# Attention-plus-MLP block kernel: bank for the first output-projection tile, staging of the early fc2 weight sets, and order of prefetches, Vector and Pool work around the hand-over between the two phases

A Trainium2 kernel in raw Bass, reviewed for correctness before it was run.

## The reference

~~~python
import numpy as np
import jax
import jax.numpy as jnp
def _softmax(x, axis=-1):
    return jax.nn.softmax(x, axis=axis)
def _gelu(x):
    return jax.nn.gelu(x, approximate=True)
def _silu(x):
    return jax.nn.silu(x)
def _sigmoid(x):
    return jax.nn.sigmoid(x)
def _layernorm(x, axis=-1, eps=1e-05):
    m = jnp.mean(x, axis=axis, keepdims=True)
    v = jnp.var(x, axis=axis, keepdims=True)
    return (x - m) / jnp.sqrt(v + eps)
def _scatter_add(tgt, idx, src, axis=0):
    return tgt.at[idx].add(src)
def _segment_sum(src, seg, n):
    return jax.ops.segment_sum(src, seg, n)
kernel_name = 'mk_xattn_seq_d1_seqx_r2_fdf5a8'
def setup_inputs(seed: int=0):
    np.random.seed(seed)
    _w = jnp.asarray
    def _rec_inputs():
        import jax
        import jax.numpy as jnp
        _rk = jax.random.key(seed)
        x = -0.0002928 + 1 * jax.random.normal(jax.random.fold_in(_rk, 1), (2, 2048, 512), jnp.float32)
        _lenS = 2048 - jax.random.randint(jax.random.fold_in(_rk, 7), (2,), 0, max(1, 2048 // 4) + 1, jnp.int32)
        _lenS2 = 77 - jax.random.randint(jax.random.fold_in(_rk, 8), (2,), 0, max(1, 77 // 4) + 1, jnp.int32)
        _ctx_1024P = jax.random.normal(jax.random.fold_in(_rk, 11), (2, 16, 512), jnp.float32)
        _ctx_1024c = jax.random.dirichlet(jax.random.fold_in(_rk, 511), 0.3 * jnp.ones((16,), jnp.float32), (2, 77))
        _ctx_1024t = jnp.einsum('bsk,bkd->bsd', _ctx_1024c, _ctx_1024P)
        _ctx_1024t = _ctx_1024t * jax.lax.rsqrt(jnp.mean(jnp.square(_ctx_1024t)) + 1e-12) * 0.953939
        ctx_1024 = -1.39393e-06 + 0.999914 * (_ctx_1024t + 0.3 * jax.random.normal(jax.random.fold_in(_rk, 611), (2, 77, 512), jnp.float32))
        _validS = jnp.arange(2048)[None, :] < _lenS[:, None]
        _validS2 = jnp.arange(77)[None, :] < _lenS2[:, None]
        _causal = jnp.tril(jnp.ones((2048, 2048), dtype=bool))
        mask_BxSxS2_bk0 = jnp.logical_not(jnp.broadcast_to(_validS2[:, None, :], (2, 2048, 77)))
        return (x, ctx_1024, mask_BxSxS2_bk0)
    x, ctx_1024, mask_BxSxS2_bk0 = _rec_inputs()
    def _L0_xattn_setup():
        import jax, jax.numpy as jnp
        import numpy as np
        EPS = 1e-05
        def layer_norm(x, w, b):
            mu = jnp.mean(x, axis=-1, keepdims=True)
            var = jnp.var(x, axis=-1, keepdims=True)
            return (x - mu) * jax.lax.rsqrt(var + EPS) * w + b
        key = jax.random.key(seed)
        ks = jax.random.split(key, 12)
        B, N, M, C = (2, 1024, 1024, 512)
        H = 16
        hid = 4 * C
        s = lambda d: 1.0 / np.sqrt(d)
        return {'x': jax.random.normal(ks[0], (B, N, C), jnp.float32), 'context': jax.random.normal(ks[1], (B, M, C), jnp.float32), 'xa_mask': jax.random.bernoulli(ks[2], 0.1, (B, N, M)), 'qn_w': jnp.ones((C,), jnp.float32), 'qn_b': jnp.zeros((C,), jnp.float32), 'cn_w': jnp.ones((C,), jnp.float32), 'cn_b': jnp.zeros((C,), jnp.float32), 'n2_w': jnp.ones((C,), jnp.float32), 'n2_b': jnp.zeros((C,), jnp.float32), 'q_w': jax.random.normal(ks[3], (C, C), jnp.float32) * s(C), 'kv_w': jax.random.normal(ks[4], (C, 2 * C), jnp.float32) * s(C), 'proj_w': jax.random.normal(ks[5], (C, C), jnp.float32) * s(C), 'proj_b': jnp.zeros((C,), jnp.float32), 'fc1_w': jax.random.normal(ks[6], (C, hid), jnp.float32) * s(C), 'fc1_b': jnp.zeros((hid,), jnp.float32), 'fc2_w': jax.random.normal(ks[7], (hid, C), jnp.float32) * s(hid), 'fc2_b': jnp.zeros((C,), jnp.float32)}
    _L0_xattn_all = _L0_xattn_setup()
    _L0_xattn_in = {k: v for k, v in _L0_xattn_all.items() if k in ('qn_w', 'qn_b', 'cn_w', 'cn_b', 'n2_w', 'n2_b', 'q_w', 'kv_w', 'proj_w', 'proj_b', 'fc1_w', 'fc1_b', 'fc2_w', 'fc2_b')}
    del _L0_xattn_all
    return {'x': x, 'ctx_1024': ctx_1024, 'mask_BxSxS2_bk0': mask_BxSxS2_bk0, 'L0_xattn_qn_w': _L0_xattn_in['qn_w'], 'L0_xattn_qn_b': _L0_xattn_in['qn_b'], 'L0_xattn_cn_w': _L0_xattn_in['cn_w'], 'L0_xattn_cn_b': _L0_xattn_in['cn_b'], 'L0_xattn_n2_w': _L0_xattn_in['n2_w'], 'L0_xattn_n2_b': _L0_xattn_in['n2_b'], 'L0_xattn_q_w': _L0_xattn_in['q_w'], 'L0_xattn_kv_w': _L0_xattn_in['kv_w'], 'L0_xattn_proj_w': _L0_xattn_in['proj_w'], 'L0_xattn_proj_b': _L0_xattn_in['proj_b'], 'L0_xattn_fc1_w': _L0_xattn_in['fc1_w'], 'L0_xattn_fc1_b': _L0_xattn_in['fc1_b'], 'L0_xattn_fc2_w': _L0_xattn_in['fc2_w'], 'L0_xattn_fc2_b': _L0_xattn_in['fc2_b']}
def reference(x, ctx_1024, mask_BxSxS2_bk0, L0_xattn_qn_w, L0_xattn_qn_b, L0_xattn_cn_w, L0_xattn_cn_b, L0_xattn_n2_w, L0_xattn_n2_b, L0_xattn_q_w, L0_xattn_kv_w, L0_xattn_proj_w, L0_xattn_proj_b, L0_xattn_fc1_w, L0_xattn_fc1_b, L0_xattn_fc2_w, L0_xattn_fc2_b):
    import jax
    import jax.numpy as jnp
    def _L0_xattn_ref(x, context, xa_mask, qn_w, qn_b, cn_w, cn_b, n2_w, n2_b, q_w, kv_w, proj_w, proj_b, fc1_w, fc1_b, fc2_w, fc2_b):
        import jax, jax.numpy as jnp
        import numpy as np
        EPS = 1e-05
        def layer_norm(x, w, b):
            mu = jnp.mean(x, axis=-1, keepdims=True)
            var = jnp.var(x, axis=-1, keepdims=True)
            return (x - mu) * jax.lax.rsqrt(var + EPS) * w + b
        B, N, C = x.shape
        M = context.shape[1]
        H = 16
        D = C // H
        scale = D ** (-0.5)
        xq = layer_norm(x, qn_w, qn_b)
        ctx = layer_norm(context, cn_w, cn_b)
        q = (xq @ q_w).reshape(B, N, H, D)
        kv = (ctx @ kv_w).reshape(B, M, 2, H, D)
        k, v = (kv[:, :, 0], kv[:, :, 1])
        attn = jnp.einsum('bnhd,bmhd->bhnm', q, k) * scale
        neg = -jnp.finfo(attn.dtype).max
        attn = jnp.where(xa_mask[:, None, :, :], neg, attn)
        attn = jax.nn.softmax(attn, axis=-1)
        out = jnp.einsum('bhnm,bmhd->bnhd', attn, v).reshape(B, N, C)
        out = out @ proj_w + proj_b
        x = x + out
        h = layer_norm(x, n2_w, n2_b)
        h = jax.nn.gelu(h @ fc1_w + fc1_b, approximate=False) @ fc2_w + fc2_b
        return x + h
    x = _L0_xattn_ref(x, ctx_1024, mask_BxSxS2_bk0, L0_xattn_qn_w, L0_xattn_qn_b, L0_xattn_cn_w, L0_xattn_cn_b, L0_xattn_n2_w, L0_xattn_n2_b, L0_xattn_q_w, L0_xattn_kv_w, L0_xattn_proj_w, L0_xattn_proj_b, L0_xattn_fc1_w, L0_xattn_fc1_b, L0_xattn_fc2_w, L0_xattn_fc2_b)
    return x
_drawn_inputs = setup_inputs
def setup_inputs(seed=0):
    import zlib
    import numpy as np
    out = dict(_drawn_inputs(seed))
    spreads = {'L0_xattn_qn_w': (1.0, 0.2),
     'L0_xattn_qn_b': (0.0, 0.401),
     'L0_xattn_cn_w': (1.0, 0.2),
     'L0_xattn_cn_b': (0.0, 0.1),
     'L0_xattn_n2_w': (1.0, 0.2),
     'L0_xattn_n2_b': (0.0, 0.1),
     'L0_xattn_proj_b': (0.0, 0.1),
     'L0_xattn_fc1_b': (0.0, 0.1),
     'L0_xattn_fc2_b': (0.0, 0.1)}
    factors = {}
    for name, (base, spread) in spreads.items():
        noise = np.random.default_rng([zlib.crc32(name.encode()), seed]).standard_normal(out[name].shape)
        drawn = base * np.exp(spread * noise) if base else spread * noise
        out[name] = jnp.asarray(drawn.astype(out[name].dtype))
    for name, factor in factors.items():
        out[name] = (out[name] * factor).astype(out[name].dtype)
    return out
~~~

## The kernel before

This version passed the check below.

Parts that the change does not touch are left out, as marked.

~~~python
import concourse.bass as bass
from concourse import mybir
F32 = mybir.dt.float32
F32R = mybir.dt.float32r
U8 = mybir.dt.uint8
ALU = mybir.AluOpType
ACT = mybir.ActivationFunctionType
AX = mybir.AxisListType
P = 128
EPS = 1e-5
FLT_MAX = 3.4028234663852886e38
HI, LO = 0, 1
PRODUCTS = ((HI, HI), (LO, HI), (HI, LO))
class Unit:
    def __init__(self, q, u):
        self.q, self.u = q, u
    def plus(self, d):
        return Unit(self.q + (self.u + d) // 2, (self.u + d) % 2)
    def slot(self):
        return (self.q % 2) * 2 + self.u
class Count:
    def __init__(self, nc, name, per, start=0):
        self.sem, self.per, self.start = nc.alloc_semaphore(name), per, start
# ... lines 24 to 30 left out
class Tally:
    def __init__(self, nc, name, per):
        self.sem, self.per = nc.alloc_semaphore(name), per
# ... lines 34 to 38 left out
def build_block(nc, x, ctx, mask, qn_w, qn_b, cn_w, cn_b, n2_w, n2_b, q_w, kv_w, proj_w, proj_b,
                fc1_w, fc1_b, fc2_w, fc2_b, out):
    B, N, C = x.shape
    M = ctx.shape[1]
    HID = fc1_w.shape[1]
    H = 16
    D = C // H
    SCALE = D ** -0.5
    KT = C // P
    HG = P // D
    GM = HG * M
    UT = 2
    UN = UT * P
    NU = B * N // UN
    START = [min(i * P, 2 * GM - P) for i in range(-(-2 * GM // P))]
    CHUNKS = [[i for i, r in enumerate(START) if r < GM], [i for i, r in enumerate(START) if r + P > GM]]
    NEW = [CHUNKS[0], [i for i in CHUNKS[1] if i not in CHUNKS[0]]]
    NC = len(CHUNKS[0])
    NP = 2 * NC + len(NEW[1])
    assert len(CHUNKS[1]) == NC and NEW[1] == list(range(NC, len(START))) and KT == 4
    SB = 512
    TB = 2 * SB
    BT = TB // P
    NB = B * N // TB
    JT = HID // P
    SETS = JT // 2
# ... lines 65 to 67 left out
    x2_dram = nc.dram_tensor("x2_scratch", [B * N, C], F32, kind="Internal").ap()
# ... lines 69 to 73 left out
    w1_scr = nc.dram_tensor("w1_scratch", [SETS, P, 7 * 4 * P], F32, kind="Internal").ap()
    w2_scr = nc.dram_tensor("w2_scratch", [SETS, P, 4 * C], F32, kind="Internal").ap()
# ... lines 76 to 101 left out
    PT = [at(f"PT{s}", [P, NP, UN], F32R) for s in "hl"]
# ... lines 103 to 161 left out
    bank = [nc.alloc_psum_tensor(f"bank{i}", [P, 512], F32) for i in range(8)]
    bA, bS, bT, bV = bank[0:2], bank[2:4], bank[4:6], bank[6:8]
    bY, bX = bank[6:8], bank[4]
    def sem(name):
        return nc.alloc_semaphore(name)
# ... lines 167 to 241 left out
    LOOP = (0, NU - 4 - BT)
    assert LOOP[1] % 2 == 0 and NORM2[LOOP[1]] == 0
    def pipeline(eng, step):
# ... lines 245 to 247 left out
        units(*LOOP, eng, lambda k: step(k, back=True, scores=True, front=True, norm=True))
        for n in range(LOOP[1], NU):
            step(static(n), back=True, scores=n + 1 < NU, front=n + 2 < NU, norm=n + 3 < NU,
                 norm2=NORM2.get(n), held=NORM2.get(n - 1), tail=n - (NU - 3) if n >= NU - 5 else None)
    def blocks(eng, block):
        block(0, -1, first=True)
        with eng.Fori(0, NB - 2) as i:
            block(i + 1, i)
        block(NB - 1, NB - 2, last=True)
    TILES = {1: (0, 1), 2: (2,), 3: (3, 4), 4: (5,), 5: (6, 7)}
    C_S4, C_S3, C_S2, C_S1, C_A11, C_A12, C_A22 = range(7)
    GROUPS = ((slice(C_A11, C_A22), w1raw[:, 0, :, :]), (slice(C_A22, 7), w1raw[:, 1, 1:2, :]),
              (slice(C_S1, C_A11), sums[:, C_S1:C_A11, :]), (slice(0, C_S1), sums[:, 0:C_S1, :]))
    FIRST, SECOND = slice(0, SB), slice(SB, TB)
    B11, B12, B21, B22 = raw[:, 0:2, FIRST], raw[:, 0:2, SECOND], raw[:, 2:4, FIRST], raw[:, 2:4, SECOND]
    T3 = B12
    HOPS = (B11, B21, T1[:, :, :], T2[:, :, :], T3, B22, T4[:, :, :])
    HOP_T = (None, None, 0, 2, 1, None, 3)
    M1, M2, M5, M6, M7, M3, M4 = range(7)
    MULS = ((C_A11, bank[0]), (C_A12, bank[1]), (C_S1, bank[2]), (C_S2, bank[3]), (C_S3, bank[5]), (C_S4, bank[0]),
            (C_A22, bank[1]))
    C11, U2, U3, U4, C12, C22, C21 = range(7)
    ADDS = ((0, M2, 1), (1, M6, 1), (2, M7, 1), (1, M5, 1), (1, M3, 1), (3, M5, 2), (2, M4, 2))
    GS = ((0, C11, 0, FIRST), (1, C12, 0, SECOND), (3, C22, 1, SECOND), (2, C21, 1, FIRST))
    def y_of(b, s, n):
        return T2[:, 0, :] if isinstance(b, int) and b == 0 and s == 0 and n == 3 else ybuf[n][:, :]
    def w2_in(s):
        return T1 if s == 0 else w2raw
    def bias2(b):
        return T2[:, 1, :] if isinstance(b, int) and b == 0 else fc2b[:, :]
    def w1_slot(s):
        return (s + 1) % 2
    def load_count(block, s):
        return (block - 1) * (16 * SETS // 2) + 16 * (s // 2 + 1)
    PLACES = []
    for odd in range(2):
        for n, i in enumerate(CHUNKS[odd]):
            for h in range(HG):
                head0, own0 = odd * GM + h * M, START[i - 1] + P if i else 0
                r0, r1 = max(head0, own0), min(head0 + M, START[i] + P)
                if r0 < r1:
                    PLACES.append((odd, n, h, r0, r1))
    def s_bank(i, prep):
        return bS[i % 2] if prep is None else (bS + bT)[i % 4]
    def slot(g_, i):
        return (g_ // 2 * len(START) + i) % NP
    def new_slots(g_):
        i, n = slot(g_, NEW[g_ % 2][0]), len(NEW[g_ % 2])
        assert i + n <= NP
        return slice(i, i + n), n
    last_unit = static(NU - 1)
    last_even = static(NU - 2)
    def key_block(part, h2, h):
        v = kbd[part][h * D:(h + 1) * D, :, 2 * h2:2 * h2 + 2, h * M:(h + 1) * M]
        return v.rearrange("p b g m -> p g b m")
    def key_psum(h2, h):
        return bank[4 + h2][h * D:(h + 1) * D, 0:2 * B * M].rearrange("p (g b m) -> p g b m", g=2, b=B)
# ... lines 305 to 307 left out
    def sync_program(sp):
# ... lines 309 to 343 left out
        def step(k, more=True):
            v_res.wait(sp, k, UT - 1)
            sp.dma_start(x2_units[k.u][:, bass.ds(k.q, 1), :, :],
                         xr[:, bass.ds(k.slot(), 1), :, :]).then_inc(d_x2st, 16)
            if more:
                sp.wait_ge(d_x2st, k.q * 32 + (k.u * 16 + 16))
                load_x(k.plus(4))
                load_mask(k.plus(4))
        def load_h(block, t):
            t_hT.wait(sp, block, t - 2)
            sp.dma_start(hring[t % 2][:, :].unsqueeze(1),
                         x2_tiles[:, bass.ds(block, 1), t, :]).then_inc(d_h[t % 2], 16)
        def load_w1raw(s):
            if s > 0:
                v_w1.wait(sp, 0, 4 * s - 3)
                p_sum.wait(sp, 0, 4 * s - 1)
            for half in range(2):
                sp.dma_start(w1raw[:, half, :, :].rearrange("p a (k n) -> p (a k) n", n=P),
                             fc1_v[s + half * SETS]).then_inc(d_w1raw, 16)
        def load_w2raw(s):
            if s == 0:
                v_hop.wait(sp, 0, 2)
                p_T.wait(sp, 0, 2)
            elif s == 1:
                sp.wait_ge(d_x2st, 16 * NU)
            else:
                p_w2.wait(sp, 0, s - 1)
            for half in range(2):
                sp.dma_start(w2_in(s)[:, half, :], fc2_v[s + half * SETS]).then_inc(d_w2raw, 16)
        def store_w1(s):
            v_w1.wait(sp, 0, 4 * s + 3)
            sp.dma_start(w1_scr[s], f32(w1r[:, w1_slot(s), :, :, :]).rearrange("p c d n -> p (c d n)")).then_inc(
                d_w1st[w1_slot(s)], 16)
        def store_w2(s):
            p_w2.wait(sp, 0, s)
            sp.dma_start(w2_scr[s], f32(w2r[:, s % 2, :, :, :]).rearrange("p j d n -> p (j d n)")).then_inc(d_w2st[s % 2], 16)
        def load_w1(block, s):
# ... lines 381 to 386 left out
        def load_acc(block, t):
            sp.dma_start(acc[t][:, :].unsqueeze(1), x2_tiles[:, bass.ds(block, 1), t, :]).then_inc(d_acc[t], 16)
        def store_out(block, t):
            v_acc.wait(sp, block, BT * (SETS - 1) + t)
            sp.dma_start(out_tiles[:, bass.ds(block, 1), t, :], acc[t][:, :].unsqueeze(1)).then_inc(d_out[t], 16)
        def load_fc2b(b):
            sp.dma_start(bias2(b), fc2_b.rearrange("(a c) -> a c", a=1).to_broadcast([P, C])).then_inc(d_fc2b, 16)
        units(0, 2, sp, step)
        load_w1raw(0)
        for n in range(2, NU - 1):
            if 0 <= n - LOOP[1] + 1 < BT:
                load_h(0, n - LOOP[1] + 1)
            step(static(n), more=n + 4 < NU)
        load_w1raw(1)
        load_w2raw(0)
        v_hop.wait(sp, 0, 3)
        p_T.wait(sp, 0, 3)
        load_fc2b(0)
        store_w1(0)
        t_proj.wait(sp, last_unit, UT - 1)
        p_projb.wait(sp, last_unit, UT - 1)
        for t in range(BT):
            load_acc(0, t)
        step(last_unit, more=False)
        def block(b, before, first=False, last=False):
            for s in range(SETS):
                if first and s == 0:
                    load_w1raw(2)
                    load_w2raw(1)
                    load_fc2b(1)
                    store_w1(1)
                if not last and s == 0:
                    load_h(b + 1, 0)
                    load_h(b + 1, 1)
                if not first and s == 0:
                    for t in range(BT + 2):
                        if t < BT:
                            store_out(before, t)
                        if t >= 2:
                            sp.wait_ge(d_out[t - 2], b * 16)
                            load_acc(b, t - 2)
                    load_w1(b, 2)
                if first:
                    if 0 < s < SETS - 1:
# ... lines 431 to 433 left out
                    store_w2(s)
                if not last:
                    for t in TILES.get(s, ()):
                        if t + 2 < BT:
                            load_h(b + 1, t + 2)
                if first:
                    if 0 < s < SETS - 1:
                        store_w1(s + 1)
                    if s == SETS - 2:
                        for i in range(2):
# ... lines 444 to 462 left out
    def gpsimd_program(pool):
# ... lines 464 to 472 left out
        def may_negate(n):
            pool.wait_ge(d_mask[n.u], n.q * 16 + 16)
            v_scores.wait(pool, n.plus(-2), UT * KT - 1)
        def negative(n):
            pool.tensor_scalar(negm[:, n.u, :, :], mask_in[:, n.u, :, :], -FLT_MAX, 1.0, ALU.mult,
                               ALU.mult).then_inc(p_neg.sem, 1)
        def step(k, back=False, scores=False, front=False, norm=False, prep=None,
                 norm2=None, held=None, tail=None):
            def add_projb(n, t):
                v = xr[:, bass.ds(n.slot(), 1), t, :]
                pool.tensor_tensor(v, v, projb[:, :].unsqueeze(1), ALU.add).then_inc(p_projb.sem, 1)
            def x_rstd():
                n = k.plus(3)
                v_veps.wait(pool, n, 0)
                v_xhat.wait(pool, n.plus(-1), UT - 1)
                power(rstd[:, :], veps[:, :], P).then_inc(p_rstd.sem, 1)
            def less_max(t):
# ... lines 490 to 505 left out
            if prep == "q":
                v_xhat.wait(pool, k.plus(2), UT - 1)
                zero_values(0)
                zero_values(1)
                may_negate(k.plus(2))
                negative(k.plus(2))
                x_rstd()
                return
            if prep == "scores":
                may_negate(k.plus(2))
                negative(k.plus(2))
                x_rstd()
                v_max.wait(pool, k.plus(1), 1)
                less_max(1).then_inc(p_less.sem, 1)
                probs(0)
                probs(1)
                pool.wait_ge(d_projb, 16)
                return
            if front:
                may_negate(k.plus(2))
            if back and tail != 2:
                add_projb(k, 0)
            if front:
                negative(k.plus(2))
            if back and tail != 2:
                add_projb(k, 1)
            if norm2 is not None:
                h_rstd(0, norm2)
            if norm:
                x_rstd()
            if tail == -2:
                w1_sums(0)
            if tail == -1:
                hop_T(0, (0, 1))
            if tail == 0:
                hop_T(0, (2, 3))
            if tail == 1:
                add_projb(last_unit, 0)
                add_projb(last_unit, 1)
            if scores:
                v_max.wait(pool, k.plus(1), 1)
                less_max(1).then_inc(p_less.sem, 1)
            if scores:
                for t in range(UT):
                    probs(t)
            if tail == 2:
                w1_sums(1)
# ... lines 553 to 567 left out
        def hop_T(b, which):
            if 0 in which:
                a_raw.wait(pool, b, BT - 1)
                v_hop.wait(pool, b, -1)
                a_hop.wait(pool, b, -1)
                pool.tensor_tensor(T1[:, :, :], B12, B11, ALU.subtract).then_inc(p_T.sem, 1)
            if 1 in which:
                pool.tensor_tensor(T3, B22, B12, ALU.subtract).then_inc(p_T.sem, 1)
            if 2 in which:
                p_T.wait(pool, b, 0)
                pool.tensor_tensor(T2[:, :, :], B22, T1[:, :, :], ALU.subtract).then_inc(p_T.sem, 1)
            if 3 in which:
                p_T.wait(pool, b, 2)
                pool.tensor_tensor(T4[:, :, :], B21, T2[:, :, :], ALU.subtract).then_inc(p_T.sem, 1)
        def w2_lo(s):
            a_w2.wait(pool, 0, s)
# ... lines 584 to 588 left out
        pipeline(pool, step)
        def block(b, before, first=False, last=False):
            for s in range(SETS):
                if not last and s == SETS - 2:
# ... lines 593 to 597 left out
                if s == 0:
                    pool.wait_ge(d_fc2b, 16 if first else 32)
                    for t in range(BT):
                        acc_bias(b, t)
# ... lines 602 to 605 left out
    def scalar_program(act):
# ... lines 607 to 619 left out
        def wp_hi(k):
            if k == 0:
                act.wait_ge(d_pw, 16)
            act.activation(wp[HI][:, k, :], praw[:, k, :], ACT.Copy).then_inc(a_wp, 1)
        def values_hi(b):
            act.wait_ge(t_vals, b + 1)
# ... lines 626 to 635 left out
        def wq_hi(k):
            act.wait_ge(d_qk[k], 16)
            act.activation(wq[HI][:, k, :], qraw[:, k, :], ACT.Copy, scale=wscale[:, k:k + 1]).then_inc(a_wq, 1)
        def step(k, back=False, scores=False, front=False, norm=False, prep=None,
                 norm2=None, held=None, tail=None):
            b, s, f = k, k.plus(1), k.plus(2)
            def x_hi(t):
                t_xT.wait(act, f, t)
                t_q.wait(act, f.plus(-1), UT - 1)
                act.activation(xT[HI][:, :, t * P:(t + 1) * P], bA[t][:, :].rearrange("p (k n) -> p k n", k=KT),
                               ACT.Copy).then_inc(a_xT.sem, 1)
# ... lines 647 to 652 left out
            def prob_hi(g_):
                for t in range(UT):
                    i = g_ * UT + t
                    if i == 0:
                        t_av.wait(act, b.plus(-1), KT - 1)
                    if i == (KT - 1) * UT:
                        t_av.wait(act, b, 0)
# ... lines 660 to 664 left out
            def av_hi(g_):
                if g_ == 0:
                    t_proj.wait(act, b.plus(-1), UT - 1)
                t_av.wait(act, b, g_)
                act.activation(aT[HI][:, g_, :], bV[g_ % 2][:, 0:UN], ACT.Copy).then_inc(a_av.sem, 1)
            def exps(t, lo, hi):
                if lo == 0:
# ... lines 672 to 775 left out
        def w1_hi(s, i):
            place, v = GROUPS[i]
            if i == 0:
                act.wait_ge(d_w1raw, 32 * (s + 1))
                if s == 0:
                    act.wait_ge(d_x2st, 16 * (NU - 2))
                elif s == 1:
                    t_probT.wait(act, last_even, KT * UT - 1)
                    t_av.wait(act, last_even, KT - 1)
                else:
                    t_M.wait(act, 0, 7 * (s - 2) + 6)
# ... lines 787 to 789 left out
            if i == 3:
                p_sum.wait(act, 0, 4 * s + 3)
                if s == 0:
                    t_av.wait(act, last_even, KT - 1)
            act.activation(w1r[:, w1_slot(s), place, HI, :], v, ACT.Copy).then_inc(a_w1.sem, 1)
        def w2_hi(s):
# ... lines 796 to 800 left out
        def h_raw(b, t):
            t_hT.wait(act, b, t)
            if t == 0:
                v_hop.wait(act, b, -1)
            bank_ = bA[0] if isinstance(b, int) and b == 0 else bX
            for k in range(KT):
# ... lines 807 to 809 left out
        def hop_hi(b, i):
            if i == 0:
                a_raw.wait(act, b, BT - 1)
            if HOP_T[i] is not None:
                p_T.wait(act, b, HOP_T[i])
            if isinstance(b, int) and b == 0:
                if i == 0:
# ... lines 817 to 819 left out
                if i == 6:
                    v_scores.wait(act, last_unit, UT * KT - 1)
            else:
                t_M.wait(act, b, i - 7)
# ... lines 824 to 838 left out
        pipeline(act, step)
        def block(b, before, first=False, last=False):
            for s in range(SETS):
                refill = not last and s == SETS - 1
# ... lines 843 to 872 left out
    def vector_program(dve):
# ... lines 874 to 923 left out
        def proj_weights(tiles):
            for k in tiles:
                dve.wait_ge(a_wp, k + 1)
                dve.tensor_tensor(wp[LO][:, k, :], praw[:, k, :], f32(wp[HI][:, k, :]), ALU.subtract).then_inc(v_wp, 1)
        def step(k, back=False, scores=False, front=False, norm=False, prep=None,
                 norm2=None, held=None, tail=None):
            b, s, f, n = k, k.plus(1), k.plus(2), k.plus(3)
            def masked(t, g_):
                i = t * KT + g_
                if i == 0:
                    p_neg.wait(dve, s, 0)
                    t_probT.wait(dve, s.plus(-2), KT * UT - 1)
                t_scores.wait(dve, s, i)
                dve.tensor_tensor(S[s.u][:, t, g_ * GM:(g_ + 1) * GM].rearrange("p (h m) -> p h m", h=HG),
                                  s_bank(i, prep)[:, 0:GM].rearrange("p (h m) -> p h m", h=HG),
                                  negm[:, s.u, t, :].unsqueeze(1).to_broadcast([P, HG, M]),
                                  ALU.add).then_inc(v_scores.sem, 1)
            def maximum(t):
                v_scores.wait(dve, s, (t + 1) * KT - 1)
                dve.tensor_reduce(nmax[:, s.u, t, :], S[s.u][:, t, :].rearrange("p (h m) -> p h m", h=H), AX.X,
                                  ALU.max, negate=True).then_inc(v_max.sem, 1)
# ... lines 945 to 964 left out
            def av_lo(g_):
                a_av.wait(dve, b, g_)
                dve.tensor_tensor(aT[LO][:, g_, :], bV[g_ % 2][:, 0:UN], f32(aT[HI][:, g_, :]),
                                  ALU.subtract).then_inc(v_av.sem, 1)
            def exp_sum():
                a_exp.wait(dve, s, 1)
                dve.tensor_reduce(esum[:, s.u, 1, :], S[s.u][:, 1, :].rearrange("p (h m) -> p h m", h=H), AX.X,
                                  ALU.add).then_inc(v_esum.sem, 1)
            def recip(t):
                if t == 1:
                    v_esum.wait(dve, s, 0)
                else:
                    a_exp.wait(dve, s, 0)
                dve.reciprocal(rsum[:, s.u, t, :], esum[:, s.u, t, :]).then_inc(v_rsum.sem, 1)
# ... lines 979 to 986 left out
                v_mv.wait(dve, n, UT - 1)
                dve.tensor_scalar(veps[:, :], mv[:, :, 1], EPS, None, ALU.add).then_inc(v_veps.sem, 1)
            def normed():
                p_rstd.wait(dve, n, 0)
                for t in range(UT):
                    t_xT.wait(dve, n.plus(-1), t)
                    dve.tensor_scalar(xhat[:, t:t + 1, :], xr[:, bass.ds(n.slot(), 1), t, :], mv[:, t, 0:1],
                                      rstd[:, t:t + 1], ALU.subtract, ALU.mult).then_inc(v_xhat.sem, 1)
            def residual(t):
                t_proj.wait(dve, b, t)
                p_projb.wait(dve, b, t)
                v = xr[:, bass.ds(b.slot(), 1), t, :]
                dve.tensor_tensor(v, bV[t][:, :].unsqueeze(1), v, ALU.add).then_inc(v_res.sem, 1)
            if prep == "rows":
                ctx_stats()
                ctx_variance()
                columns()
                stats((0,))
                ctx_normed()
                stats((1,))
                v_bn.wait(dve, n, UT - 1)
                variance()
                return
            if prep == "q":
                ctxT_half()
                n = f
                normed()
                n = k.plus(3)
                wq_lo(0)
                wq_lo(1)
# ... lines 1017 to 1089 left out
            if tail == 2:
                hop_lo(0, 3)
            if norm and prep is None:
                variance()
            if back:
# ... lines 1095 to 1097 left out
                y_add(0, 0, C11)
            if front:
                q_lo(0)
            if back:
                av_lo(1)
                prob_lo(3)
            if norm and prep is None:
                normed()
            if scores and prep is None and tail != 1:
                maximum(1)
            if norm2 is not None:
                h_normed(0, norm2)
            if back:
                av_lo(2)
            if tail == 2:
                y_add(0, 0, U2)
                hop_lo(0, 4)
            if front:
                q_lo(1)
            if back:
                av_lo(3)
            if scores and prep is None:
                recip(0)
            if scores and prep is None:
                exp_sum()
                recip(1)
            if tail == 1:
                hop_lo(0, 0)
                w1_lo(0, 0)
                hop_lo(0, 1)
            if tail == 2:
                w1_lo(1, 0)
                w1_lo(1, 1)
                hop_lo(0, 5)
            if back:
                residual(0)
            if tail == 2:
                hop_lo(0, 6)
                w1_lo(1, 2)
                w1_lo(1, 3)
            if back:
                residual(1)
            if tail == 1:
                w1_lo(0, 1)
                w1_lo(0, 2)
                hop_lo(0, 2)
        def w1_lo(s, i):
            place, v = GROUPS[i]
            a_w1.wait(dve, 0, 4 * s + i)
            dve.tensor_tensor(w1r[:, w1_slot(s), place, LO, :], v, f32(w1r[:, w1_slot(s), place, HI, :]),
                              ALU.subtract).then_inc(v_w1.sem, 1)
        def hop_lo(b, i):
            a_hop.wait(dve, b, i)
            dve.tensor_tensor(hop[i][:, LO, :, :], HOPS[i], f32(hop[i][:, HI, :, :]), ALU.subtract).then_inc(v_hop.sem, 1)
        def h_stats(b, t):
            dve.wait_ge(d_h[t % 2], b * (16 * BT // 2) + (16 * (t // 2) + 16))
# ... lines 1154 to 1162 left out
        def y_add(b, s, i):
# ... lines 1164 to 1169 left out
            if isinstance(b, int) and b == 0 and s == 1 and i == C22:
                dve.wait_ge(d_x2st, 16 * NU)
            dve.tensor_tensor(y_of(b, s, n), MULS[m][1][:, :], y_of(b, s, other), ALU.add).then_inc(v_c.sem, 1)
        def g_lo(b, s, i):
            n, _, half, v = GS[i]
            a_ghi.wait(dve, b, 4 * s + i)
# ... lines 1176 to 1183 left out
        def block(b, before, first=False, last=False):
# ... lines 1185 to 1189 left out
            for s in range(SETS):
# ... lines 1191 to 1199 left out
                if not last and s == SETS - 1:
# ... lines 1201 to 1206 left out
                    y_add(b, s, C22)
                    hop_lo(b + 1, 2)
                    y_add(b, s, C21)
                    add(s, 0)
                    add(s, 1)
                    hop_lo(b + 1, 3)
                    add(s, 2)
                    add(s, 3)
                    add(s, 4)
                    g_lo(b, s, 0)
                    add(s, 5)
                    g_lo(b, s, 1)
                    g_lo(b, s, 2)
                    add(s, 6)
                    g_lo(b, s, 3)
                    add(s, 7)
                    hop_lo(b + 1, 4)
                    hop_lo(b + 1, 5)
                    continue
                if len(tiles) > 0:
                    h_stats(b + 1, tiles[0])
                    v_hbn.wait(dve, b + 1, tiles[0])
                if made:
                    w1_lo(s + 1, 0)
                    w1_lo(s + 1, 1)
                if not (first and s == 0):
                    y_add(b, s, U2)
                if len(tiles) > 0:
                    h_variance(b + 1, tiles[0])
                y_add(b, s, U3)
                y_add(b, s, U4)
                y_add(b, s, C12)
                y_add(b, s, C22)
                y_add(b, s, C21)
                add(s, 0)
                g_lo(b, s, 0)
                add(s, 1)
                if len(tiles) > 0:
                    h_normed(b + 1, tiles[0])
                add(s, 2)
                g_lo(b, s, 1)
                add(s, 3)
                if len(tiles) > 1:
                    h_stats(b + 1, tiles[1])
                    v_hbn.wait(dve, b + 1, tiles[1])
                add(s, 4)
                if len(tiles) > 1:
                    h_variance(b + 1, tiles[1])
                if made:
                    w1_lo(s + 1, 2)
                add(s, 5)
                if made:
                    w1_lo(s + 1, 3)
                add(s, 6)
                if len(tiles) > 1:
                    h_normed(b + 1, tiles[1])
                add(s, 7)
                if last and s == SETS - 1:
                    g_lo(b, s, 2)
                    g_lo(b, s, 3)
            if last:
                for t in range(BT):
                    acc_add(b, SETS - 1, t)
        blocks(dve, block)
    def tensor_program(pe):
        pe.wait_ge(p_ident, 2)
        def busy(n):
            for _ in range(n):
                pe.matmul(bank[6][:, 0:P], ident[:, :], ident[:, :], start=True, stop=True)
        busy(8)
        pe.wait_ge(d_rows, 16 * 7)
        pe.transpose(bank[7][:, 0:40], rows[:, :], ident[0:40, 0:40]).then_inc(t_cols, 1)
# ... lines 1279 to 1314 left out
                              start=(k == 0), stop=(k == KT - 1))
            i.then_inc(t_vals, 1)
        def step(k, back=False, scores=False, front=False, norm=False, prep=None,
                 norm2=None, held=None, tail=None):
            b, s, f = k, k.plus(1), k.plus(2)
            def score(t, g_):
                i = t * KT + g_
                if prep is None and i == 0:
                    v_q.wait(pe, s, UT - 1)
                if prep is not None and i in (0, 2):
                    v_q.wait(pe, s, i // 2)
                v_scores.wait(pe, s, i - (2 if prep is None else 4))
                for n, (w, d) in enumerate(PRODUCTS):
                    mm = pe.matmul(s_bank(i, prep)[:, 0:GM], qT[d][:, g_, t * P:(t + 1) * P], kbd[w][:, s.u, g_, :],
                                   start=(n == 0), stop=(n == 2))
                mm.then_inc(t_scores.sem, 1)
            def x_T(t):
                v_xhat.wait(pe, f, t)
                v_q.wait(pe, f.plus(-1), t)
                if t == 0 and held is not None:
                    a_raw.wait(pe, 0, held)
                for c in range(KT):
                    mm = pe.transpose(bA[t][:, c * P:(c + 1) * P], xhat[:, t, c * P:(c + 1) * P], ident[:, :])
                mm.then_inc(t_xT.sem, 1)
            def q(m):
                if m == 0:
                    v_xT.wait(pe, f, UT - 1)
                n = 0
                for c in range(KT):
                    for w, d in PRODUCTS:
                        mm = pe.matmul(bA[m // 2][:, (m % 2) * UN:(m % 2 + 1) * UN], wq[w][:, c, m * P:(m + 1) * P],
                                       xT[d][:, c, :], start=(n == 0), stop=(n == 3 * KT - 1))
                        n += 1
                if m % 2:
                    mm.then_inc(t_q.sem, 1)
            def prob_T1(g_, t):
                i = g_ * UT + t
                if g_ == 0:
                    p_prob.wait(pe, b, t)
                v_probT.wait(pe, b, i - 2)
                for n, c in enumerate(NEW[g_ % 2]):
                    r = g_ // 2 * 2 * GM + START[c]
                    mm = pe.transpose(bT[i % 2][:, n * P:(n + 1) * P], S[b.u][:, t, r:r + P], ident[:, :])
                mm.then_inc(t_probT.sem, 1)
            def prob_T(g_):
                for t in range(UT):
                    prob_T1(g_, t)
            def av(g_):
                if g_ == 0:
                    pe.wait_ge(d_vbd[b.u], 16 * len(PLACES))
                v_probT.wait(pe, b, g_ * UT + UT - 1)
                if g_ < 2:
                    v_res.wait(pe, b.plus(-1), g_)
                else:
                    v_av.wait(pe, b, g_ - 2)
                n = 0
                for c, i in enumerate(CHUNKS[g_ % 2]):
                    for w, d in PRODUCTS:
                        mm = pe.matmul(bV[g_ % 2][:, 0:UN], vbd[b.u][:, w, g_ * NC + c, :], PT[d][:, slot(g_, i), :],
                                       start=(n == 0), stop=(n == 3 * NC - 1))
                        n += 1
                mm.then_inc(t_av.sem, 1)
            def proj(t):
                n = 0
                for c in range(KT):
                    if t == 0 and c in (0, KT - 1):
                        v_av.wait(pe, b, KT - 2 + (c > 0))
                    for w, d in PRODUCTS:
                        mm = pe.matmul(bV[t][:, :], aT[d][:, c, t * P:(t + 1) * P], wp[w][:, c, :],
                                       start=(n == 0), stop=(n == 3 * KT - 1))
                        n += 1
                mm.then_inc(t_proj.sem, 1)
            if prep == "rows":
                return
            if prep == "q":
                ctx_T()
                q_bias(0)
                keys(0)
                x_T(0)
                x_T(1)
                keys(1)
# ... lines 1396 to 1462 left out
            if back:
                av(3)
            if norm2 is not None:
                v_q.wait(pe, f, 0)
                h_T(0, norm2)
# ... lines 1468 to 1470 left out
        def mul(b, s, i, first=False):
            if s == 0:
                v_hop.wait(pe, b, i)
            if first:
                v_w1.wait(pe, 0, 4 * s + (0, 0, 2, 3, 3, 3, 3)[i])
            elif i == M1:
                pe.wait_ge(d_w1[w1_slot(s)], load_count(b, s))
            if first and s == 0:
                if i == M1:
                    v_q.wait(pe, last_unit, 0)
                elif i == M2:
                    v_q.wait(pe, last_unit, 1)
                elif i == M5:
                    v_scores.wait(pe, last_unit, UT * KT - 1)
                elif i == M7:
                    v_probT.wait(pe, last_unit, KT * UT - 1)
            if i == M1:
                v_c.wait(pe, b, 7 * (s - 1) + C12)
            elif i == M2:
                v_c.wait(pe, b, 7 * (s - 1) + C21)
            elif i == M5:
                v_c.wait(pe, b, 7 * (s - 1) + C22)
            elif i == M6:
                v_c.wait(pe, b, 7 * (s - 1) + U2)
            elif i == M7:
                v_c.wait(pe, b, 7 * (s - 1) + U3)
            elif i == M3:
                a_cp.wait(pe, b, s)
            else:
                v_c.wait(pe, b, 7 * s + C11)
            c, bank_ = MULS[i]
            for kk in range(2):
                for n, (w, d) in enumerate(PRODUCTS):
                    mm = pe.matmul(bank_[:, :], w1r[:, w1_slot(s), c, w, kk * P:(kk + 1) * P], hop[i][:, d, kk, :],
                                   start=(kk == 0 and n == 0), stop=(kk == 1 and n == 2))
            mm.then_inc(t_M.sem, 1)
        def h_T(b, t):
            v_hhat.wait(pe, b, t)
            a_raw.wait(pe, b, t - 1)
            bank_ = bA[0] if isinstance(b, int) and b == 0 else bX
            for c in range(KT):
                mm = pe.transpose(bank_[:, c * P:(c + 1) * P], hring[t % 2][:, c * P:(c + 1) * P], ident[:, :])
            mm.then_inc(t_hT.sem, 1)
        def w2_ready(b, s, first):
            if first:
# ... lines 1516 to 1518 left out
        def fc2(b, s, t, first=False):
# ... lines 1520 to 1523 left out
            if first and s == 0 and t == 0:
                v_res.wait(pe, last_unit, UT - 1)
            v_acc.wait(pe, b, BT * s + t - 2)
            n = 0
            for j in range(2):
                for w, d in PRODUCTS:
                    mm = pe.matmul(bY[t % 2][:, :], gT[s % 2][:, j, d, t * P:(t + 1) * P], w2r[:, s % 2, j, w, :],
                                   start=(n == 0), stop=(n == 5))
                    n += 1
            mm.then_inc(t_fc2.sem, 1)
        pipeline(pe, step)
        def block(b, before, first=False, last=False):
            def out(s, t):
                if s > 0:
# ... lines 1538 to 1564 left out
INPUTS = ["x", "ctx_1024", "mask_BxSxS2_bk0"] + [
    f"L0_xattn_{n}" for n in ("qn_w", "qn_b", "cn_w", "cn_b", "n2_w", "n2_b", "q_w", "kv_w", "proj_w", "proj_b",
                              "fc1_w", "fc1_b", "fc2_w", "fc2_b")]
def kernel(**inputs):
# ... lines 1569 to 1573 left out
    for name in INPUTS:
        a = np.ascontiguousarray(inputs[name])
        arrays[f"in_{name}"] = a
        args.append(nc.dram_tensor(f"in_{name}", a.shape, mybir.dt.from_np(a.dtype), kind="ExternalInput").ap())
    args.append(nc.dram_tensor("out_0", inputs["x"].shape, F32, kind="ExternalOutput").ap())
# ... lines 1579 to 1581 left out
~~~

## The change

The change shortens stalls in the attention pipeline and at its hand-over to the MLP. The first projection tile goes to the second score bank while scores are running, so the next unit's first attention-value product no longer waits for the residual add. The second fc2 weight set is staged in `T4` as soon as that buffer is free, the first two row tiles of block 1 are prefetched before the last unit, and weight splits, GELU splits and the rstd computation move to where their engines have slack.

~~~diff
--- before.py
+++ after.py
@@ -271,9 +271,9 @@
     GS = ((0, C11, 0, FIRST), (1, C12, 0, SECOND), (3, C22, 1, SECOND), (2, C21, 1, FIRST))
     def y_of(b, s, n):
         return T2[:, 0, :] if isinstance(b, int) and b == 0 and s == 0 and n == 3 else ybuf[n][:, :]
     def w2_in(s):
-        return T1 if s == 0 else w2raw
+        return (T1, T4)[s] if s < 2 else w2raw
     def bias2(b):
         return T2[:, 1, :] if isinstance(b, int) and b == 0 else fc2b[:, :]
     def w1_slot(s):
         return (s + 1) % 2
@@ -288,8 +288,10 @@
                 if r0 < r1:
                     PLACES.append((odd, n, h, r0, r1))
     def s_bank(i, prep):
         return bS[i % 2] if prep is None else (bS + bT)[i % 4]
+    def proj_bank(t, scores):
+        return bS[1] if t == 0 and scores else bV[t]
     def slot(g_, i):
         return (g_ // 2 * len(START) + i) % NP
     def new_slots(g_):
         i, n = slot(g_, NEW[g_ % 2][0]), len(NEW[g_ % 2])
@@ -364,8 +366,11 @@
             if s == 0:
                 v_hop.wait(sp, 0, 2)
                 p_T.wait(sp, 0, 2)
             elif s == 1:
+                v_hop.wait(sp, 0, 6)
+                p_T.wait(sp, 0, 3)
+            elif s == 2:
                 sp.wait_ge(d_x2st, 16 * NU)
             else:
                 p_w2.wait(sp, 0, s - 1)
             for half in range(2):
@@ -396,8 +401,10 @@
         for n in range(2, NU - 1):
             if 0 <= n - LOOP[1] + 1 < BT:
                 load_h(0, n - LOOP[1] + 1)
             step(static(n), more=n + 4 < NU)
+        load_h(1, 0)
+        load_h(1, 1)
         load_w1raw(1)
         load_w2raw(0)
         v_hop.wait(sp, 0, 3)
         p_T.wait(sp, 0, 3)
@@ -412,11 +419,12 @@
             for s in range(SETS):
                 if first and s == 0:
                     load_w1raw(2)
                     load_w2raw(1)
+                    store_w1(1)
+                    sp.wait_ge(d_x2st, 16 * NU)
                     load_fc2b(1)
-                    store_w1(1)
-                if not last and s == 0:
+                if not (first or last) and s == 0:
                     load_h(b + 1, 0)
                     load_h(b + 1, 1)
                 if not first and s == 0:
                     for t in range(BT + 2):
@@ -530,14 +538,14 @@
             if back and tail != 2:
                 add_projb(k, 1)
             if norm2 is not None:
                 h_rstd(0, norm2)
-            if norm:
-                x_rstd()
             if tail == -2:
                 w1_sums(0)
             if tail == -1:
                 hop_T(0, (0, 1))
+            if norm:
+                x_rstd()
             if tail == 0:
                 hop_T(0, (2, 3))
             if tail == 1:
                 add_projb(last_unit, 0)
@@ -995,9 +1003,9 @@
             def residual(t):
                 t_proj.wait(dve, b, t)
                 p_projb.wait(dve, b, t)
                 v = xr[:, bass.ds(b.slot(), 1), t, :]
-                dve.tensor_tensor(v, bV[t][:, :].unsqueeze(1), v, ALU.add).then_inc(v_res.sem, 1)
+                dve.tensor_tensor(v, proj_bank(t, scores)[:, :].unsqueeze(1), v, ALU.add).then_inc(v_res.sem, 1)
             if prep == "rows":
                 ctx_stats()
                 ctx_variance()
                 columns()
@@ -1106,10 +1114,14 @@
             if scores and prep is None and tail != 1:
                 maximum(1)
             if norm2 is not None:
                 h_normed(0, norm2)
+            if tail == 1:
+                w1_lo(0, 0)
             if back:
                 av_lo(2)
+            if tail == 1:
+                hop_lo(0, 0)
             if tail == 2:
                 y_add(0, 0, U2)
                 hop_lo(0, 4)
             if front:
@@ -1121,10 +1133,8 @@
             if scores and prep is None:
                 exp_sum()
                 recip(1)
             if tail == 1:
-                hop_lo(0, 0)
-                w1_lo(0, 0)
                 hop_lo(0, 1)
             if tail == 2:
                 w1_lo(1, 0)
                 w1_lo(1, 1)
@@ -1225,9 +1235,9 @@
                     continue
                 if len(tiles) > 0:
                     h_stats(b + 1, tiles[0])
                     v_hbn.wait(dve, b + 1, tiles[0])
-                if made:
+                if made and s < SETS - 2:
                     w1_lo(s + 1, 0)
                     w1_lo(s + 1, 1)
                 if not (first and s == 0):
                     y_add(b, s, U2)
@@ -1248,9 +1258,16 @@
                 add(s, 3)
                 if len(tiles) > 1:
                     h_stats(b + 1, tiles[1])
                     v_hbn.wait(dve, b + 1, tiles[1])
+                if last and s == SETS - 1:
+                    g_lo(b, s, 2)
                 add(s, 4)
+                if last and s == SETS - 1:
+                    g_lo(b, s, 3)
+                if made and s == SETS - 2:
+                    w1_lo(s + 1, 0)
+                    w1_lo(s + 1, 1)
                 if len(tiles) > 1:
                     h_variance(b + 1, tiles[1])
                 if made:
                     w1_lo(s + 1, 2)
@@ -1260,11 +1277,8 @@
                 add(s, 6)
                 if len(tiles) > 1:
                     h_normed(b + 1, tiles[1])
                 add(s, 7)
-                if last and s == SETS - 1:
-                    g_lo(b, s, 2)
-                    g_lo(b, s, 3)
             if last:
                 for t in range(BT):
                     acc_add(b, SETS - 1, t)
         blocks(dve, block)
@@ -1323,8 +1337,10 @@
                     v_q.wait(pe, s, UT - 1)
                 if prep is not None and i in (0, 2):
                     v_q.wait(pe, s, i // 2)
                 v_scores.wait(pe, s, i - (2 if prep is None else 4))
+                if prep is None and i == 1:
+                    v_res.wait(pe, k.plus(-1), 0)
                 for n, (w, d) in enumerate(PRODUCTS):
                     mm = pe.matmul(s_bank(i, prep)[:, 0:GM], qT[d][:, g_, t * P:(t + 1) * P], kbd[w][:, s.u, g_, :],
                                    start=(n == 0), stop=(n == 2))
                 mm.then_inc(t_scores.sem, 1)
@@ -1362,11 +1378,11 @@
             def av(g_):
                 if g_ == 0:
                     pe.wait_ge(d_vbd[b.u], 16 * len(PLACES))
                 v_probT.wait(pe, b, g_ * UT + UT - 1)
-                if g_ < 2:
-                    v_res.wait(pe, b.plus(-1), g_)
-                else:
+                if g_ == 1:
+                    v_res.wait(pe, b.plus(-1), 1)
+                elif g_ > 1:
                     v_av.wait(pe, b, g_ - 2)
                 n = 0
                 for c, i in enumerate(CHUNKS[g_ % 2]):
                     for w, d in PRODUCTS:
@@ -1375,13 +1391,17 @@
                         n += 1
                 mm.then_inc(t_av.sem, 1)
             def proj(t):
                 n = 0
+                if t == 0 and scores:
+                    v_scores.wait(pe, s, UT * KT - 1)
+                elif t == 0:
+                    v_av.wait(pe, b, KT - 2)
                 for c in range(KT):
-                    if t == 0 and c in (0, KT - 1):
-                        v_av.wait(pe, b, KT - 2 + (c > 0))
+                    if t == 0:
+                        v_av.wait(pe, b, c)
                     for w, d in PRODUCTS:
-                        mm = pe.matmul(bV[t][:, :], aT[d][:, c, t * P:(t + 1) * P], wp[w][:, c, :],
+                        mm = pe.matmul(proj_bank(t, scores)[:, :], aT[d][:, c, t * P:(t + 1) * P], wp[w][:, c, :],
                                        start=(n == 0), stop=(n == 3 * KT - 1))
                         n += 1
                 mm.then_inc(t_proj.sem, 1)
             if prep == "rows":
@@ -1481,8 +1501,10 @@
                 elif i == M2:
                     v_q.wait(pe, last_unit, 1)
                 elif i == M5:
                     v_scores.wait(pe, last_unit, UT * KT - 1)
+                elif i == M6:
+                    v_res.wait(pe, last_even, 0)
                 elif i == M7:
                     v_probT.wait(pe, last_unit, KT * UT - 1)
             if i == M1:
                 v_c.wait(pe, b, 7 * (s - 1) + C12)
~~~

## The check

The check is the build for the chip, then a run in the instruction-level simulator with its race detector on. The run must end, and the outputs must be finite and agree with the reference within bounds. The ways it can end:

A. it passes
B. a data race: two accesses to the same memory (SBUF, PSUM or DRAM) that nothing orders, a PSUM bank conflict among them
C. a semaphore race: a wait that different increments can meet, or an increment or clear that is not ordered with a wait and can change what the wait sees
D. deadlock or hang: instructions wait on each other for ever, whether the build finds the cycle, the simulator stops, or the run times out
E. NaN or inf turns up in an output or on the way
F. wrong values: finite, but they differ from the reference by more than the check allows
G. a read of memory that was never written or still holds another tile's data, or an access out of bounds
H. the build refuses the kernel: no space, an operand or instruction that the hardware rules do not allow, or a check of the builder such as low-precision accumulation
I. the chip stops the program with an error

## The review, before the run

**Bank 3 (`bS[1]`), the new home of proj(0).**
- Entry: `v_scores.wait(pe, s, UT * KT - 1)` waits for all eight score tiles of unit k+1 to be read out. `maximum(1)` needs the same count and normally precedes `av_lo(2)`, so Vector does not need proj to get there.
- Exit: `residual(0)` reads the same bank through `proj_bank(t, scores)`. Both engines see the same `scores` flag: true for units 0–14, false for 15.
- Next writer: score i=1 of the next step waits `v_res.wait(pe, k.plus(-1), 0)`. Scores 3, 5 and 7 follow in PE order.
- For k=0 the wait is for the same count as it already was in `av`. Prep scores skip the wait.
- After the pipeline, M6 is the next writer of bank 3. It gains `v_res.wait(pe, last_even, 0)`, which is unit 14, the last unit with scores.
- PE's score i=1 in step k now waits for Vector's `residual(0)` of step k-1, near the end of that step. The Vector and Pool work shown for step k-1 needs only PE work of step k-1, so no cycle appears.

**Bank 6 (`bV[0]`).**
- `av(0)` loses its wait. The last reader of the bank is `av_lo(2)` of the previous unit.
- proj(0) waits `v_av.wait(pe, b, c)` for c=0..3, so PE has already seen that read end. The ScalarE read comes before it through `a_av`.
- Unit 15 writes `bV[0]` after `v_av.wait(pe, b, KT - 2)`. Then fc2 waits `v_res(last_unit, 1)`. Bank 7 keeps its `v_res` wait.

**`T4` as fc2 set 1.**
- The last readers are hop 6 on ScalarE and Vector. `v_hop(0,6)` covers both, and `p_T(0,3)` covers Pool's write.
- `hop_T(1, 3)` rewrites `T4` late in block 0. It should follow Pool's own `w2_lo(1)`, the same scheme by which `T1` already serves set 0.
- `w2raw` is now first used by set 2, behind `d_x2st` 16·16=256. Set 3 waits `p_w2(0,2)`.
- `load_fc2b(1)` lost its implied wait and gets an explicit `sp.wait_ge(d_x2st, 16 * NU)`.

**Least trusted: `d_w2raw`.**
- Set 2 used to wait for set 1 to be consumed (`p_w2(0,1)`). It now waits only for `d_x2st`, so both loads may share the semaphore in flight.
- The Trainium skill's DMA page advises one semaphore per in-flight slot.
- The loads are on the same sync queue and are issued a set apart. `d_fc2b` already had two loads with no visible Pool wait between them, and that version passed.

**Prefetch of block 1.**
- `load_h(1,0/1)` waits `t_hT` for tiles 6 and 7 of block 0, so both `hring` slots are free.
- The rows read belong to unit 8. Its store is among those that were waited for one by one up to unit 11.
- The guard `not (first or last)` leaves exactly one load per tile.

**Vector, step 14.**
- `w1_lo(0,0)` now precedes `av_lo(2)`, and `hop_lo(0,0)` precedes `av_lo(3)`.
- The ScalarE order is hidden. What it would plausibly wait for is `t_av` up to 3, which needs `v_av` only up to 1 and `prob_lo(3)`, both earlier on Vector.
- `w1_hi(0,0)` waits `d_x2st` 224, units 0–13. Store 14 still follows residual(14), after `w1_lo(0,0)`, so it cannot feed that wait.

**Other moves.**
- Pool's `x_rstd` after `hop_T(0,(0,1))`: that waits for `a_raw(0,7)`, which PE's `x_T` in the same step also needs before `normed` can run. No cycle.
- `w1_lo(7,0/1)` after `add(6,4)` keeps the order 0..3. It would hang only if PE ran set 7's M1 before fc2(5,4), and nothing shown suggests that.
- `g_lo(7,2/3)` moves earlier in the last block. Its inputs C22 and C21 are already added, and the count order is unchanged.

Shapes, dtypes and arithmetic do not change: `T4` is used exactly like `T1`, and proj fills one 512-column bank in one start/stop group.

A 0.80, B 0.06, C 0.05, D 0.06, E 0.003, F 0.012, G 0.005, H 0.007, I 0.003
Forecast: A

## The result

The version failed with a semaphore race.

~~~text
SemaphoreRace: SP (I-310) increments semaphore 184:d_w2raw from 32 to 48 and is not ordered after Activation (I-2304)'s wait for it >= 32, which can be met by SP (I-285) (incremented it to 16), SP (I-286) (incremented it to 32) and also by SP (I-286) (incremented it to 32) and this update: on hardware the wait may pass after either.
~~~

## The repair

A later version passed the same check. Against the failing version:

~~~diff
--- before.py
+++ after.py
@@ -209,19 +209,20 @@
     p_rstd = count("p_rstd", 1)
     v_xhat = count("v_xhat", UT)
     p_projb = count("p_projb", UT)
     p_neg = count("p_neg", 1)
     counts1 = [v_scores, t_probT, v_probT, t_av, t_proj, v_res, t_q, v_q]
     d_w1 = [sem("d_w1_0"), sem("d_w1_1")]
     d_w2 = [sem("d_w2_0"), sem("d_w2_1")]
     d_w1st = [sem("d_w1st0"), sem("d_w1st1")]
     d_w2st = [sem("d_w2st0"), sem("d_w2st1")]
-    d_w1raw, d_w2raw, d_fc2b = sem("d_w1raw"), sem("d_w2raw"), sem("d_fc2b")
+    d_w1raw, d_fc2b = sem("d_w1raw"), sem("d_fc2b")
+    d_w2raw = [sem("d_w2raw0"), sem("d_w2raw1")]
     d_h = [sem("d_h0"), sem("d_h1")]
     d_acc = [sem(f"d_acc{t}") for t in range(BT)]
     d_out = [sem(f"d_out{t}") for t in range(BT)]
     def tally(name, per):
         return Tally(nc, name, per)
     p_sum, a_w1, v_w1 = tally("p_sum", 4 * SETS), tally("a_w1", 4 * SETS), tally("v_w1", 4 * SETS)
     a_w2, p_w2 = tally("a_w2", SETS), tally("p_w2", SETS)
     v_hbn, v_hmv, v_hve = tally("v_hbn", BT), tally("v_hmv", BT), tally("v_hve", BT)
     p_hrs, v_hhat, t_hT, a_raw = tally("p_hrs", BT), tally("v_hhat", BT), tally("t_hT", BT), tally("a_raw", BT)
@@ -365,22 +366,23 @@
         def load_w2raw(s):
             if s == 0:
                 v_hop.wait(sp, 0, 2)
                 p_T.wait(sp, 0, 2)
             elif s == 1:
                 v_hop.wait(sp, 0, 6)
                 p_T.wait(sp, 0, 3)
             elif s == 2:
                 sp.wait_ge(d_x2st, 16 * NU)
+                p_w2.wait(sp, 0, s - 2)
             else:
                 p_w2.wait(sp, 0, s - 1)
             for half in range(2):
-                sp.dma_start(w2_in(s)[:, half, :], fc2_v[s + half * SETS]).then_inc(d_w2raw, 16)
+                sp.dma_start(w2_in(s)[:, half, :], fc2_v[s + half * SETS]).then_inc(d_w2raw[s % 2], 16)
         def store_w1(s):
             v_w1.wait(sp, 0, 4 * s + 3)
             sp.dma_start(w1_scr[s], f32(w1r[:, w1_slot(s), :, :, :]).rearrange("p c d n -> p (c d n)")).then_inc(
                 d_w1st[w1_slot(s)], 16)
         def store_w2(s):
             p_w2.wait(sp, 0, s)
             sp.dma_start(w2_scr[s], f32(w2r[:, s % 2, :, :, :]).rearrange("p j d n -> p (j d n)")).then_inc(d_w2st[s % 2], 16)
         def load_w1(block, s):
             t_M.wait(sp, block, 7 * (s - 2) + 6)
@@ -795,19 +797,19 @@
                     act.wait_ge(d_w1st[w1_slot(s)], 16 * (s // 2))
             if i == 2:
                 p_sum.wait(act, 0, 4 * s)
             if i == 3:
                 p_sum.wait(act, 0, 4 * s + 3)
                 if s == 0:
                     t_av.wait(act, last_even, KT - 1)
             act.activation(w1r[:, w1_slot(s), place, HI, :], v, ACT.Copy).then_inc(a_w1.sem, 1)
         def w2_hi(s):
-            act.wait_ge(d_w2raw, 32 * (s + 1))
+            act.wait_ge(d_w2raw[s % 2], 32 * (s // 2 + 1))
             if s >= 2:
                 t_fc2.wait(act, 0, BT * (s - 1) - 1)
                 act.wait_ge(d_w2st[s % 2], 16 * (s // 2))
             act.activation(w2r[:, s % 2, :, HI, :], w2_in(s)[:, :, :], ACT.Copy).then_inc(a_w2.sem, 1)
         def h_raw(b, t):
             t_hT.wait(act, b, t)
             if t == 0:
                 v_hop.wait(act, b, -1)
             bank_ = bA[0] if isinstance(b, int) and b == 0 else bX
~~~

## Which parts matter

Each of these was run through the same check:

- only the part of the repair at lines 374 to 374 (from `else:`) of the failing version: failed with a semaphore race, as before
- the repair without its part at lines 374 to 374 (from `else:`) of the failing version: passed the check

## Why

**The counts.** `load_w2raw` issues two DMAs per set, and in the failing version each one adds 16 to the single semaphore `d_w2raw`. Set 0 takes it 0→16→32, and set 1's first half takes it 32→48. ScalarE's `w2_hi(s)` waits with `act.wait_ge(d_w2raw, 32 * (s + 1))`, so set 0's wait is for 32. The message therefore reads as follows: I-285 and I-286 are set 0's halves, I-310 is set 1's first half, and I-2304 is the wait in `w2_hi(0)`.

Nothing proves that `w2_hi(0)` has passed its wait, or that both halves of set 0 have landed, when set 1's load starts. I-310's increments may then stand in for the missing ones of I-285, and the value 32 no longer means that `T1` holds set 0.

**What the change removed.** Set 1 used to sit behind `sp.wait_ge(d_x2st, 16 * NU)`. It now sits behind `v_hop.wait(sp, 0, 6)` and `p_T.wait(sp, 0, 3)`. These make `T4` free as a buffer. They say nothing about set 0's DMAs or about `w2_hi(0)`.

They also add almost no order. SP has already passed `v_res.wait(sp, k, UT - 1)` in `step(last_unit, more=False)`. Vector runs `hop_lo(0, 6)` before `residual(1)` in that same step.

For the same reason, the old `d_x2st` wait added only the completion of x2 stores here, unit 15's among them. SP issued unit 15's store after set 0's loads, on the same queue. The likely reading is that the checker took that completion as proof that set 0's increments had landed. How the checker derives it is not shown.

**A second pair.** Set 2 lost `p_w2.wait(sp, 0, s - 1)` and keeps only `d_x2st`. The stores that `d_x2st` counts were all issued before set 1's loads, so it proves nothing about set 1. Its increment 64→80 against the wait for 64 looks open in the same way. No run reported this pair.

**The repair.** Two edits belong together and cure the fault. They are `d_w2raw = [sem("d_w2raw0"), sem("d_w2raw1")]` with `.then_inc(d_w2raw[s % 2], 16)`, and `act.wait_ge(d_w2raw[s % 2], 32 * (s // 2 + 1))`.

- Set 1 now counts on its own semaphore and cannot help to meet set 0's wait.
- The next increment on a semaphore comes two sets later. For sets 3 and up, `p_w2.wait(sp, 0, s - 1)` puts it after Pool's `w2_lo(s - 1)`. That waits for `a_w2`, so ScalarE's earlier waits have passed.
- With 8 sets, each semaphore ends at 128, which is what `w2_hi(6)` and `w2_hi(7)` wait for.

This is a real ordering by separate counters, not a silenced report.

**The added wait.** `p_w2.wait(sp, 0, s - 2)` for set 2 is not needed for the check. Alone it failed with a semaphore race as before, which fits, since it does not touch set 1. The repair without it passed. `store_w2(0)` already waits `p_w2.wait(sp, 0, s)` in block 0's first trip, probably ahead of set 2's load. The line that calls `load_w2raw(2)` is left out.

The proj bank move, the `load_h` prefetch and the Vector and Pool reorderings stayed unchanged in the version that passed.

## On a chip

It could do harm: the Trainium skill's page "DMA: Bandwidth & Descriptors" says that when two DMAs in flight share one semaphore, early increments of the later one can let a wait pass before the earlier one has fully landed. Here ScalarE would then copy stale `T1` bytes into `w2r`, and fc2 would use wrong weights without any error. Set 1 is issued well after set 0, behind unit 15's `v_res` wait, so the window looks narrow; no chip run is shown.

## The review in hindsight

The review named `d_w2raw` as the place of least trust and cited the rule of one semaphore per in-flight slot, yet gave C 0.05. It tested only set 2 against set 1. For set 1 it checked the buffer ("The last readers are hop 6 on ScalarE and Vector") and never asked what the removed `d_x2st` wait had done for the counter.

It then closed the doubt with "The loads are on the same sync queue and are issued a set apart. `d_fc2b` already had two loads with no visible Pool wait between them, and that version passed." Issue order does not order completions against another engine's wait.

The precedent points the other way. Between the two `load_fc2b` calls stood the `d_x2st` wait inside `load_w2raw(1)`, and the change kept it there as an explicit `sp.wait_ge(d_x2st, 16 * NU)`. The review noted that very line a few sentences earlier. Set 1's load now comes before it, so `d_w2raw` lost the guard that `d_fc2b` kept.

The form of `w2_hi`'s wait was left out of the listing. Two increments of 16 per set on one semaphore were visible, and so was the header of a `w2_hi(s)` that takes one set.

## What to carry to other kernels

When a load is moved to a new buffer and gets a new wait, check two things separately: that the buffer is free, and that the completion semaphore's earlier consumer has already passed its wait, or that the increments it waits for have landed. A removed wait may have been ordering the counter even though it was about something else. If two loads can be in flight together and a wait takes the count of only one of them, give each slot its own semaphore, and make the next load on that slot wait for the consumer; being issued later on the same queue is not enough. Before leaning on a precedent that passed, find which wait stood between its two increments.
